# A change to a kernel

A Trainium2 kernel in raw Bass. Each change is traced through the code before it is run; then its result is given, and at the end why.

## The inputs

From the reference program:

~~~python
kernel_name = 'mk_early_fusion_d1_tok_img1024_r4_90e978'
~~~

The reference program's inputs, by name, type and shape:

~~~text
x: float32 [64, 3, 96, 96]
txt: float32 [64, 128, 256]
L0_tok_cls_token: float32 [1, 1, 256]
L0_tok_cls_pos_embedding: float32 [1, 1, 256]
L0_tok_ln1_g: float32 [768]
L0_tok_ln1_b: float32 [768]
L0_tok_W: float32 [768, 256]
L0_tok_bias: float32 [256]
L0_tok_ln2_g: float32 [256]
L0_tok_ln2_b: float32 [256]
L0_attn_W_q: float32 [256, 256]
L0_attn_W_k: float32 [256, 256]
L0_attn_W_v: float32 [256, 256]
L0_attn_W_o: float32 [256, 256]
L0_attn_W_down_kv: float32 [256, 64]
L0_attn_W_up_k: float32 [64, 256]
L0_attn_W_up_v: float32 [64, 256]
L0_ffn_ln1_w: float32 [256]
L0_ffn_ln1_b: float32 [256]
L0_ffn_ln2_w: float32 [256]
L0_ffn_ln2_b: float32 [256]
L0_ffn_attn_gate_w: float32 [256, 8]
L0_ffn_q_w: float32 [8, 256, 128]
L0_ffn_q_b: float32 [8, 128]
L0_ffn_k_w: float32 [256, 128]
L0_ffn_k_b: float32 [128]
L0_ffn_v_w: float32 [256, 128]
L0_ffn_v_b: float32 [128]
L0_ffn_o_w: float32 [8, 128, 256]
L0_ffn_o_b: float32 [8, 256]
L0_ffn_rel_table: float32 [129, 128]
L0_ffn_ff_gate_w: float32 [256, 16]
L0_ffn_ff_w1: float32 [16, 256, 128]
L0_ffn_ff_b1: float32 [16, 128]
L0_ffn_ff_w2: float32 [16, 128, 256]
L0_ffn_ff_b2: float32 [16, 256]
~~~

## The kernel

This version passes the check below. Parts that the changes do not touch are left out, as marked.

~~~python
import concourse.bass as bass
from concourse import mybir
from concourse.alu_op_type import AluOpType as ALU
from contextlib import ExitStack
F32 = mybir.dt.float32
BF16 = mybir.dt.bfloat16
U32 = mybir.dt.uint32
ACT = mybir.ActivationFunctionType
AX = mybir.AxisListType
D = 256
HALF = D // 128
PATCH, CH, GRID = 16, 3, 6
NPATCH = GRID * GRID
TXT = 128
SEQ = 1 + NPATCH + TXT
PAIR = 2 * SEQ
TT = PAIR // 3
PF = CH * PATCH * PATCH
PC = PF // 128
HEADS, HD, GROUPS = 16, 16, 4
LAT = 64
# ... lines 22 to 27 stand in the diff
SPAN = 2 * SEQ - 1
EPS = 1e-5
ARENA = 26200
SLOTS = [(0, 0, 0, 128, 0), (1, 0, 128, 64, 0), (1, 64, 138, 64, 1), (2, 0, 202, 128, 1)]
HEAD_STEPS = HEADS + 4
EXPERT_STEPS = (3, 5, 7, 9, 11, 13, 14, 15, 16, 17, 18, 19)
def spread(ap, n):
    return bass.AP(ap.tensor, ap.offset, [list(ap.ap[0]), [0, n], list(ap.ap[-1])])
def columns(ap, n):
    return bass.AP(ap.tensor, ap.offset, [list(x) for x in ap.ap] + [[0, n]])
def ends_of(ap):
    return bass.AP(ap.tensor, ap.offset + 128, [list(ap.ap[0]), [SEQ, 2], [-128, 2], [1, REM]])
def at(eng, value):
    return value if isinstance(value, int) else eng.to_reg(value)
def wait_all(eng, *pairs):
    found = [(sem, at(eng, value)) for sem, value in pairs]
    for sem, value in found:
        eng.wait_ge(sem, value)
def early_fusion(nc, t, out):
    images = t["x"].shape[0]
    pairs = images // 2
# ... lines 49 to 53 left out
    with ctx:
# ... lines 55 to 70 left out
        def sem(name):
            return ctx.enter_context(nc.semaphore(name))
        banks = [ctx.enter_context(nc.psum_tensor(f"bank{b}", [128, 512], F32)) for b in range(8)]
        S_BANKS = banks[0:2]
        PT, CT, HB, GB = banks[2], banks[3], banks[4], banks[5]
# ... lines 76 to 97 left out
        maskc = sb("maskc", [2 * REM, 2])
# ... lines 99 to 104 left out
        kw = sb("kw", [128, HALF, 128])
        kb = sb("kb", [128, 1])
        vw = sb("vw", [128, HALF, 128])
        vb = sb("vb", [128, 128])
        vbm = sb("vbm", [2 * REM, 2, 128])
# ... lines 110 to 142 left out
        x1T = within("late", [128, HALF, PAIR])
# ... lines 144 to 148 left out
        x1R = within("late", [128, HALF, 2, 2 * REM])
# ... lines 150 to 159 left out
        cts = within("late", [128, PAIR])
        ctn = within("late", [128, GROUPS, PAIR])
        kmT = within("late", [128, PAIR])
        vm = within("late", [128, 2, 2, 128])
        vmr = within("late", [2 * REM, 2, 2, 128])
        qm = within("late", [128, EA, PAIR])
        span = within("late", [128, 2, 3, SPAN])
# ... lines 167 to 194 left out
        pool_turn = sem("pool_turn")
# ... lines 196 to 214 left out
        h_free = sem("h_free")
# ... lines 216 to 219 left out
        feat_ready = sem("feat_ready")
# ... lines 221 to 233 left out
        pt_taken = sem("pt_taken")
        pv_done = sem("pv_done")
        cts_ready = sem("cts_ready")
# ... lines 237 to 243 left out
        mk_done = sem("mk_done")
        mk_act = sem("mk_act")
        mk_dve = sem("mk_dve")
        top_diff = sem("top_diff")
        top_exp = sem("top_exp")
        gates_ready = sem("gates_ready")
        gates_tran = sem("gates_tran")
        gatesT_ready = sem("gatesT_ready")
        q_done = sem("q_done")
# ... lines 253 to 259 stand in the diff
        moa_done = sem("moa_done")
        fg_done = sem("fg_done")
        fgates_ready = sem("fgates_ready")
        fg_tran = sem("fg_tran")
        fgT_ready = sem("fgT_ready")
        up_done = sem("up_done")
        relu_ready = sem("relu_ready")
        gated_ready = sem("gated_ready")
# ... lines 268 to 273 left out
        XN, TRAN, FEAT = 2, 4, 4
        UNITS = HEADS + EA
        PROJ, PACT = 11, 11
        @block.sync
        def _(sp):
            for step in range(patch_steps):
                if step:
                    sp.wait_ge(pvar, 2 * step)
                for c in range(CH):
                    sp.dma_start(xin[:, c * PATCH:(c + 1) * PATCH, :].rearrange("r p w -> r (p w)"),
                                 t["x"][step * PI:(step + 1) * PI, c].rearrange("b (g p) w -> b g (p w)", g=GRID)
                                 ).then_inc(x_in, 16)
                if step:
                    sp.wait_ge(ptok, step)
                    sp.dma_start(tokens_dram[(step - 1) * PI * NPATCH:step * PI * NPATCH, :].rearrange("(r w) d -> r (w d)", w=GRID),
                                 ytok[:, :, :].rearrange("r w d -> r (w d)")).then_inc(pst_out, 16)
            sp.wait_ge(ptok, patch_steps)
            sp.dma_start(tokens_dram[(patch_steps - 1) * PI * NPATCH:patch_steps * PI * NPATCH, :].rearrange("(r w) d -> r (w d)", w=GRID),
                         ytok[:, :, :].rearrange("r w d -> r (w d)")).then_inc(pst_out, 16)
            sp.wait_ge(cls_sum, 1)
            sp.dma_start(cls_dram[:, :], clsr[:, :]).then_inc(cls_out, 16)
            sp.wait_ge(cls_out, 16)
            sp.wait_ge(pst_out, 16 * patch_steps)
            def load(n):
                if not (isinstance(n, int) and n == 0):
                    sp.wait_ge(h_free, at(sp, n * 1))
                pieces = []
                for a in range(2):
                    pieces += [("c", a, 0, a * SEQ, 1), ("p", a, 0, a * SEQ + 1, NPATCH), ("t", a, 0, a * SEQ + 1 + NPATCH, TXT)]
                for kind, a, first, row, count in pieces:
                    while count:
# ... lines 305 to 307 left out
                            s = cls_dram[a:a + 1, :]
                        elif kind == "p":
                            s = tokens_dram[bass.ds(n * 2 * NPATCH + a * NPATCH + first, m), :]
                        else:
                            s = t["txt"].rearrange("b s d -> (b s) d")[bass.ds(n * 2 * TXT + a * TXT + first, m), :]
                        sp.dma_start(h_in[r:r + m, tile, :], s).then_inc(h_loaded, 16)
# ... lines 314 to 320 stand in the diff
                skew(n, EA - 1)
            def skew(n, e):
                r = at(sp, n * (EA // 2 * 16) + (e // 2 + 1) * 16)
                sp.wait_ge(span_out[e % 2], r)
                base = e * 3 * 128 * SPAN
                T = span_dram[:, :, :].tensor
                for slot, row, rows, q0 in ((0, 0, 128, 0), (2, 0, 128, REM), (1, 0, REM, 128), (1, 128 - REM, REM, 0)):
                    s = bass.AP(T, base + (slot * 128 + row) * SPAN + SEQ - 1 - q0, [[SPAN - 1, rows], [1, SEQ]])
                    sp.dma_start(bias[row:row + rows, e, slot, :], s).then_inc(bias_in[e], 16)
            def store(n):
                rows = out.rearrange("b s d -> (b s) d")
                r = at(sp, n * 1 + 1)
                sp.wait_ge(y_ready, r)
                sp.dma_start(rows[bass.ds(n * PAIR, PAIR), :].rearrange("(c p) d -> p c d", p=TT), resid[:, :, :]).then_inc(stored, 16)
            load(0)
            sp.wait_ge(bias_zero, 1)
            load(1)
            spans(0)
            with sp.Fori(0, pairs - 2) as n:
# ... lines 340 to 342 left out
            store(pairs - 2)
            spans(pairs - 1)
            store(pairs - 1)
            sp.wait_ge(stored, 16 * pairs)
        @block.gpsimd
        def _(pool):
# ... lines 349 to 361 left out
            def pair(n, more):
                for g in range(GROUPS):
                    if g:
                        wait_all(pool, (rsum_ready, n * GROUPS + g + 1), (rb_done, n * GROUPS + g))
                    else:
                        pool.wait_ge(rsum_ready, at(pool, n * GROUPS + 1))
                    pool.sem_inc(pool_turn, 1)
                    nc.gpsimd.tensor_copy(rsx[:, :, :].rearrange("p s (h d) -> p s h d", d=32), columns(rsum[:, :, 4 * g:4 * g + 4], 32)).then_inc(rsx_ready, 1)
                inverse_root(var_ready, rstd_ready, n * 3 + 1)
                inverse_root(var_ready, rstd_ready, n * 3 + 2)
                for k in range(HALF):
                    pool.wait_ge(feat_ready, at(pool, n * FEAT + 1 + k))
                    pool.sem_inc(pool_turn, 1)
                    nc.gpsimd.tensor_copy(x1R[:, k].rearrange("p a (b r) -> p a b r", b=2), ends_of(x1T[:, k, :])).then_inc(x1r_ready, 1)
# ... lines 376 to 385 stand in the diff
            inverse_root(avar_ready, arstd_ready, 1)
            pair(0, True)
            with pool.Fori(0, pairs - 2) as n:
                pair(n + 1, True)
            pair(pairs - 1, False)
        @block.scalar
        def _(act):
# ... lines 393 to 416 left out
            load(maskc[:], t["mask_cols"])
# ... lines 418 to 421 left out
            for k in range(HALF):
# ... lines 423 to 442 left out
            for j in range(4):
                act.dma_start(wo[32 * j:32 * j + HD, :, :],
                              t["L0_attn_W_o"].rearrange("(g j d) n -> j d g n", g=GROUPS, j=4)[j]).then_inc(wpad_in, 16)
# ... lines 446 to 458 left out
            def features(n, k, dst, gain):
                for c in range(HALF):
                    act.wait_ge(xn_tran, at(act, n * TRAN + 2 * k + c + 1))
                    nc.scalar.activation(dst[:, c, :], S_BANKS[c][:, 0:PAIR], ACT.Identity,
                                         bias=lnw[:, gain + 1, c:c + 1], scale=lnw[:, gain, c:c + 1]).then_inc(feat_ready, 1)
            def early_features(p, c):
                act.wait_ge(axn_tran, at(act, p * 2 + c + 1))
                nc.scalar.copy(xaT[:, c, :], GB[:, 0:PAIR]).then_inc(afeat_ready, 1)
            def take_queries(p):
                for g in range(GROUPS):
                    act.wait_ge(proj_done, at(act, p * PROJ + g + 1))
                    nc.scalar.copy(qT[:, g, :], (CT, PT)[g % 2][:, 0:PAIR]).then_inc(proj_act, 1)
            def take_latent(p):
                act.wait_ge(proj_done, at(act, p * PROJ + 5))
                nc.scalar.copy(latT[:, :], CT[0:LAT, 0:PAIR]).then_inc(proj_act, 1)
                nc.scalar.copy(latR[:, :, :].rearrange("p a (b r) -> p a b r", b=2), ends_of(CT[0:LAT, 0:PAIR])).then_inc(proj_act, 1)
            def take_keys(p):
                for g in range(GROUPS):
                    act.wait_ge(proj_done, at(act, p * PROJ + 6 + g))
                    nc.scalar.copy(kT[:, g, :], (PT, CT)[g % 2][:, 0:PAIR]).then_inc(proj_act, 1)
            def take_values(p):
                act.wait_ge(proj_done, at(act, p * PROJ + 10))
                nc.scalar.copy(v_main[:, :, :, 0:HD].rearrange("p a h d -> p (a h) d"), PT[:, :].rearrange("p (h d) -> p h d", d=HD)).then_inc(proj_act, 1)
            def softmax_row(n, u, parity):
                act.wait_ge(max_ready, at(act, n * UNITS + u + 1))
                for s in range(3):
                    acc = sums[:, s, u:u + 1] if u < HEADS else msum[:, u - HEADS, s:s + 1]
                    last = nc.scalar.activation(prob[:, parity, s, u % 2 * SEQ:(u % 2 + 1) * SEQ], sc[:, u % 2, s, :], ACT.Exp,
                                                bias=nmax[:, u % 2, s:s + 1], scale=1.0, accum_out=acc)
                last.then_inc(prob_ready, 1)
            def take_main(n, u):
                p, h = divmod(u, 2)
                act.wait_ge(pt_done, at(act, n * (3 * UNITS // 2) + 3 * p + h + 1))
                nc.scalar.copy(ptm[:, u % 4, :], PT[:, 0:WIDE]).then_inc(pt_taken, 1)
            def take_rem(n, p):
                act.wait_ge(pt_done, at(act, n * (3 * UNITS // 2) + 3 * p + 3))
                nc.scalar.copy(ptr[:, p % 2, :], PT[0:2 * REM, 0:WIDE]).then_inc(pt_taken, 1)
            def relu(m, e):
                if e == 0:
                    act.wait_ge(up_done, at(act, m * EF + 1))
                else:
                    wait_all(act, (up_done, m * EF + e + 1), (gated_ready, m * EF + e))
                nc.scalar.activation(hr[:, :], HB[:, 0:PAIR], ACT.Relu, bias=b1[:, e:e + 1], scale=1.0).then_inc(relu_ready, 1)
            def top_exp_step(n, k):
                act.wait_ge(top_diff, at(act, n * 2 + k + 1))
                rows = 128 if k == 0 else TT
                nc.scalar.activation(ge[0:rows, :], gd[0:rows, :], ACT.Exp).then_inc(top_exp, 1)
            def gate_rows(m):
                act.wait_ge(fg_tran, at(act, m * 2 + 1))
                nc.scalar.copy(gatesT_f[:, :], HB[0:EF, 0:PAIR]).then_inc(fgT_ready, 1)
                act.wait_ge(fg_tran, at(act, m * 2 + 2))
                nc.scalar.copy(partsT[:, :], GB[0:3 * EF, 0:PAIR]).then_inc(fgT_ready, 1)
            def latent_attention(n, m):
                e = 0
# ... lines 513 to 518 stand in the diff
                        softmax_row(n, h, (h // 2) % 2)
# ... lines 520 to 531 stand in the diff
            def mixture_of_attention(n, more):
# ... lines 533 to 544 stand in the diff
                            wait_all(act, (rel_done, n * EA + x + 1), (span_out[x % 2], n * (EA // 2 * 16) + x // 2 * 16))
                        else:
                            act.wait_ge(rel_done, at(act, n * EA + x + 1))
                        nc.scalar.copy(span[:, x % 2, :, SEQ - 1 - MAXP:SEQ + MAXP],
                                       S_BANKS[x % 2][:, 0:3 * REL].rearrange("p (s r) -> p s r", s=3)).then_inc(rel_mid, 1)
# ... lines 550 to 563 stand in the diff
                    take_queries(n + 1)
                features(n, 1, x2T, 2)
                if more:
                    take_latent(n + 1)
                top_exp_step(n, 1)
                if more:
                    take_keys(n + 1)
                    take_values(n + 1)
# ... lines 572 to 578 left out
            mixture_of_attention(0, True)
            with act.Fori(0, pairs - 2) as n:
                latent_attention(n + 1, n)
                mixture_of_attention(n + 1, True)
            latent_attention(pairs - 1, pairs - 2)
            mixture_of_attention(pairs - 1, False)
            gate_rows(pairs - 1)
            for e in range(EF):
                relu(pairs - 1, e)
        @block.vector
        def _(dve):
            count = [0]
            def link(i):
                count[0] += 1
                return i.then_inc(dve_step, 1)
# ... lines 594 to 600 left out
            nc.vector.tensor_tensor(clsr[:], clsr[:], clsp[:], ALU.add).then_inc(cls_sum, 1)
# ... lines 602 to 606 left out
            nc.vector.tensor_scalar(vbm[:, 1, :], vb[0:2 * REM, :], maskc[:, 1:2], None, ALU.mult).then_inc(setup_dve, 1)
# ... lines 608 to 612 left out
            nc.vector.tensor_copy(wlat[:, :, :], CT[:, 0:HALF * LAT].rearrange("p (k l) -> p k l", k=HALF)).then_inc(setup_dve, 1)
            xw = xin[:, :, :].rearrange("r q (g w) -> r g q w", g=GRID)
            for step in range(patch_steps):
# ... lines 616 to 623 left out
                nc.vector.tensor_scalar(pve[:, :], pmv[:, :, 1], EPS, None, ALU.add).then_inc(pvar, 1)
# ... lines 625 to 636 left out
                for w in range(GRID):
                    u = step * GRID + w
                    dve.wait_ge(pmm, u + 1)
                    nc.vector.tensor_tensor(ytok[:, w, :], (CT, PT)[u % 2][0:PR, 0:D], tbias[0:PR, :], ALU.add).then_inc(padd, 1)
# ... lines 641 to 649 left out
                nc.vector.tensor_scalar(pve[:, :], pmv[:, :, 1], EPS, None, ALU.add).then_inc(pvar, 1)
# ... lines 651 to 656 left out
                nc.vector.tensor_tensor(ytok[:], ytok[:], peb[:], ALU.add).then_inc(ptok, 1)
            def variance(x, var):
# ... lines 659 to 664 left out
                nc.vector.tensor_scalar(ve[:, :], mv[:, :, 1], EPS, None, ALU.add).then_inc(var, 1)
# ... lines 666 to 694 left out
            def scores(n, u):
                if u < 2:
                    dve.wait_ge(sc_done, at(dve, n * UNITS + u + 1))
                    if not (isinstance(n, int) and n == 0):
                        dve.wait_ge(prob_ready, at(dve, n * UNITS + u - 1))
                else:
                    wait_all(dve, (sc_done, n * UNITS + u + 1), (prob_ready, n * UNITS + u - 1))
# ... lines 702 to 709 left out
                dve.wait_ge(sc_taken, at(dve, n * UNITS + u + 1))
                nc.vector.tensor_reduce(nmax[:, u % 2, :], sc[:, u % 2], AX.X, ALU.max, negate=True).then_inc(max_ready, 1)
            def gate_hidden(m, e):
                if e >= 2:
                    wait_all(dve, (relu_ready, m * EF + e + 1), (down_done, m * EF + e - 1))
                else:
                    dve.wait_ge(relu_ready, at(dve, m * EF + e + 1))
                nc.vector.tensor_tensor(hg[:, e % 2, :], GB[:, 0:PAIR], hr[:, :], ALU.mult).then_inc(gated_ready, 1)
            def finish(m):
                dve.wait_ge(down_done, at(dve, m * EF + EF))
                link(nc.vector.tensor_tensor(resid[:, 0:2, :], ACC[0][0:TT, :].rearrange("p (c d) -> p c d", c=2), resid[:, 0:2, :], ALU.add))
                nc.vector.tensor_tensor(resid[:, 2, :], ACC[1][0:TT, 0:D], resid[:, 2, :], ALU.add).then_inc(y_ready, 1)
            def remainder_values(p):
                dve.wait_ge(proj_done, at(dve, p * PROJ + 11))
                link(nc.vector.tensor_tensor(v_rem[:, 0, :, 0:HD], CT[0:2 * REM, 0:D].rearrange("p (h d) -> p h d", d=HD), maskr[:], ALU.mult))
                nc.vector.tensor_tensor(v_rem[:, 1, :, 0:HD], CT[0:2 * REM, D:2 * D].rearrange("p (h d) -> p h d", d=HD), maskr[:], ALU.mult).then_inc(proj_dve, 1)
            def latent_attention(n, m):
                e = 0
                for h in range(HEAD_STEPS):
                    if h >= 4 and h % 4 == 0 and h <= HEADS:
                        g = h // 4 - 1
                        dve.wait_ge(prob_ready, at(dve, n * UNITS + h))
                        nc.vector.reciprocal(rsum[:, :, 4 * g:4 * g + 4], sums[:, :, 4 * g:4 * g + 4]).then_inc(rsum_ready, 1)
                    if h < HEADS:
                        scores(n, h)
                    if h >= 7 and h % 4 == 3:
                        g = (h - 7) // 4
                        wait_all(dve, (rb_done, n * GROUPS + g + 1), (cts_ready, n * (GROUPS + EA) + g + 1))
                        rb = bass.AP(CT[:, :].tensor, 0, [list(CT[:, :].ap[0]), [IMG1, 2], [1, SEQ]])
                        nc.vector.tensor_tensor(ctn[:, g, :].rearrange("p (a q) -> p a q", a=2), rb,
                                                cts[:, :].rearrange("p (a q) -> p a q", a=2), ALU.mult).then_inc(ctn_ready, 1)
                    if m is not None and h in EXPERT_STEPS:
                        gate_hidden(m, e)
                        e += 1
            def mixture_of_attention(n, m, more):
                e = len(EXPERT_STEPS)
                if m is not None:
# ... lines 747 to 749 left out
                link(nc.vector.tensor_tensor(h1[:, 0:2, :], S_BANKS[0][0:TT, :].rearrange("p (c d) -> p c d", c=2), h_in[:, 0:2, :], ALU.add))
                nc.vector.tensor_tensor(h1[:, 2, :], S_BANKS[1][0:TT, 0:D], h_in[:, 2, :], ALU.add).then_inc(h_free, 1)
                dve.wait_ge(h_free, at(dve, n * 1 + 1))
                variance(h1, var_ready)
                if m is not None:
# ... lines 755 to 759 left out
                if m is not None:
                    gate_hidden(m, e)
                    e += 1
                normalized(rstd_ready, n * 3 + 2, src, xn, xn_ready)
                if m is not None:
                    while e < EF:
                        gate_hidden(m, e)
# ... lines 767 to 787 stand in the diff
                for x in range(EA + 1):
                    if x < EA:
                        scores(n, HEADS + x)
                    if x >= 1:
                        e = x - 1
                        dve.wait_ge(prob_ready, at(dve, n * UNITS + HEADS + e + 1))
                        link(nc.vector.reciprocal(mrs[:, e, :], msum[:, e, :]))
                        linked()
                        link(nc.vector.tensor_tensor(mw[:, e, :], mrs[:, e, :], gates_a[:, :, e], ALU.mult))
                        linked()
                        for s in range(3):
                            p = prob[:, e // 2 % 2, s, e % 2 * SEQ:(e % 2 + 1) * SEQ]
                            last = nc.vector.tensor_scalar(p, p, mw[:, e, s:s + 1], None, ALU.mult)
# ... lines 801 to 806 stand in the diff
                    if more and x == 4:
                        normalized(arstd_ready, n + 2, h_in, xn, axn_ready)
                dve.wait_ge(moa_done, at(dve, n * 1 + 1))
                link(nc.vector.tensor_tensor(x2[:, 0:2, :], ACC[0][0:TT, :].rearrange("p (c d) -> p c d", c=2), src[:, 0:2, :], ALU.add))
                link(nc.vector.tensor_tensor(x2[:, 2, :], ACC[1][0:TT, 0:D], src[:, 2, :], ALU.add))
                linked()
                variance(x2, var_ready)
                if m is not None:
                    dve.wait_ge(stored, at(dve, m * 16 + 16))
                link(nc.vector.tensor_tensor(resid[:], x2[:], h1[:], ALU.add))
                normalized(rstd_ready, n * 3 + 3, x2, xn, xn_ready)
                dve.wait_ge(fg_done, at(dve, n * 1 + 1))
                link(nc.vector.tensor_copy(glog[0:TT], GB[0:TT, 0:3 * EF].rearrange("p (s e) -> p s e", s=3)))
                linked()
                link(gates_of(n, 1, TT, range(3), EF, gates_f))
                linked()
                link(nc.vector.tensor_copy(gpb[:, :, 0, :], gates_f[:]))
                linked()
                link(nc.vector.tensor_tensor(grest[:], gates_f[:], gpb[:, :, 0, :], ALU.subtract))
                linked()
                link(nc.vector.tensor_copy(gpb[:, :, 1, :], grest[:]))
                linked()
                link(nc.vector.tensor_tensor(gparts[:, :, 2, :], grest[:], gpb[:, :, 1, :], ALU.subtract))
                nc.vector.tensor_copy(gparts[:, :, 0:2, :].rearrange("p s a e -> p s (a e)"), gpb[:, :, 0:2, :].rearrange("p s a e -> p s (a e)")).then_inc(fgates_ready, 1)
                if more:
# ... lines 832 to 837 left out
            mixture_of_attention(0, None, True)
            restart()
            with dve.Fori(0, pairs - 2) as n:
                latent_attention(n + 1, n)
                mixture_of_attention(n + 1, n, True)
                restart()
            latent_attention(pairs - 1, pairs - 2)
# ... lines 845 to 849 left out
        def _(pe):
            mm = nc.tensor.matmul
# ... lines 852 to 863 left out
            pe.wait_ge(wpad_in, 16 * (HALF + 1 + 4))
# ... lines 865 to 886 left out
            def transposes(n, k):
                pe.wait_ge(xn_ready, at(pe, n * XN + k + 1))
                for c in range(HALF):
                    for j in range(3):
                        last = nc.tensor.transpose(S_BANKS[c][:, j * TT:(j + 1) * TT], xn[:, j, c * 128:(c + 1) * 128], I[0:TT, 0:TT])
                    last.then_inc(xn_tran, 1)
# ... lines 893 to 897 left out
            def project(n, part):
# ... lines 899 to 913 left out
                if part == 2:
                  taken(6)
                  for g in range(GROUPS):
                    if g >= 2:
                        taken(5 + g)
                    mm((PT, CT)[g % 2][:, 0:PAIR], wupk[:, 4 * g:4 * g + 4, :].rearrange("p h d -> p (h d)"), latT[:, :], start=True, stop=True).then_inc(proj_done, 1)
# ... lines 920 to 932 left out
            def head_scores(n, h):
# ... lines 934 to 936 left out
                if h >= 2:
                    pe.wait_ge(sc_taken, at(pe, n * UNITS + h - 1))
# ... lines 939 to 942 left out
            def tran_main(n, u):
                p, h = divmod(u, 2)
                k = n * (3 * UNITS // 2) + 3 * p + h
                ready = prob_ready if u < HEADS else mw_ready
                value = n * UNITS + u + 1 if u < HEADS else n * EA + (u - HEADS) + 1
                if u == 0:
                    pe.wait_ge(ready, at(pe, value))
                else:
                    wait_all(pe, (ready, value), (pt_taken, k))
                for s in range(3):
                    last = nc.tensor.transpose(PT[:, s * 128:(s + 1) * 128], prob[:, p % 2, s, (SEQ + REM) * h:(SEQ + REM) * h + 128], I[:])
                last.then_inc(pt_done, 1)
            def tran_rem(n, p):
                pe.wait_ge(pt_taken, at(pe, n * (3 * UNITS // 2) + 3 * p + 2))
                for s in range(3):
                    last = nc.tensor.transpose(PT[0:2 * REM, s * 128:(s + 1) * 128], prob[:, p % 2, s, 128:128 + 2 * REM], I[:])
                last.then_inc(pt_done, 1)
            def group_values(n, g):
                value = n * (3 * UNITS // 2) + 6 * g + 6
                if g:
                    wait_all(pe, (pt_taken, value), (ctn_ready, n * GROUPS + g))
                else:
                    wait_all(pe, (pt_taken, value), (proj_dve, n + 1))
                for a in range(2):
                    q0 = a * IMG1
                    for j in range(4):
                        mm(CT[32 * j:32 * j + 32, a * SEQ:(a + 1) * SEQ], v_main[:, a, 4 * g + j, :], ptm[:, j, q0:q0 + SEQ],
                           start=True, stop=False, tile_position=(0, 32 * j))
                    for j in range(4):
                        last = mm(CT[32 * j:32 * j + 32, a * SEQ:(a + 1) * SEQ], v_rem[:, a, 4 * g + j, :], ptr[:, j // 2, q0:q0 + SEQ],
                                  start=False, stop=True, tile_position=(0, 32 * j))
                last.then_inc(pv_done, 1)
            def group_divisors(n, g):
                wait_all(pe, (rsx_ready, n * GROUPS + g + 1), (cts_ready, n * (GROUPS + EA) + g + 1))
                for s in range(3):
                    last = mm(CT[:, s * 128:(s + 1) * 128], rsx[:, s, :], I[:], start=True, stop=True)
                last.then_inc(rb_done, 1)
            def out_project(n):
                pe.wait_ge(ctn_ready, at(pe, n * GROUPS + GROUPS))
                pe.wait_ge(sc_taken, at(pe, n * UNITS + HEADS))
                for j in range(3):
                    for g in range(GROUPS):
                        last = mm(S_BANKS[j // 2][0:TT, (j % 2) * D:(j % 2 + 1) * D], ctn[:, g, j * TT:(j + 1) * TT], wo[:, g, :],
                                  start=g == 0, stop=g == GROUPS - 1)
                last.then_inc(oproj_done, 1)
            def expert_up(m, e):
# ... lines 989 to 997 stand in the diff
                for j in range(3):
                    last = nc.tensor.transpose(HB[0:EF, j * TT:(j + 1) * TT], gates_f[:, j, :], I[0:TT, 0:TT])
                last.then_inc(fg_tran, 1)
                for j in range(3):
                    last = nc.tensor.transpose(GB[0:3 * EF, j * TT:(j + 1) * TT], gparts[:, j, :, :].rearrange("p a e -> p (a e)"), I[0:TT, 0:TT])
                last.then_inc(fg_tran, 1)
            def into_tiles(first, last_, lhs, rhs, seq_start):
                for j in range(3):
                    i = mm(ACC[j // 2][0:TT, (j % 2) * D:(j % 2 + 1) * D], lhs(j), rhs,
                           start=seq_start and j != 1, stop=last_, skip_group_check=True)
                return i
            def expert_down(m, e):
                if e == 0:
                    into_tiles(True, False, lambda j: gatesT_f[:, j * TT:(j + 1) * TT], b2[:, :], True)
                pe.wait_ge(gated_ready, at(pe, m * EF + e + 1))
                into_tiles(False, e == EF - 1, lambda j: hg[:, e % 2, j * TT:(j + 1) * TT], w2[:, e, :], False).then_inc(down_done, 1)
# ... lines 1014 to 1052 stand in the diff
                        for k in range(HALF):
                            last = mm(GB[:, (2 * b + a) * 128:(2 * b + a + 1) * 128], x1T[:, k, k0:k0 + 128], vw[:, k, :], start=k == 0, stop=k == 1)
                last.then_inc(mk_done, 1)
# ... lines 1056 to 1062 stand in the diff
                        last = mm(PT[row:row + rows, s * EA:(s + 1) * EA], x1T[:, k, col:col + rows], gatew[:, k, :], start=k == 0, stop=k == 1, tile_position=(0, row))
                last.then_inc(mk_done, 1)
                for e in range(EA + 1):
# ... lines 1066 to 1074 stand in the diff
                        last.then_inc(q_done, 1)
                    if e >= 1:
                        x = e - 1
                        if x >= 2:
                            wait_all(pe, (q_ready, n * EA + x + 1), (rel_mid, n * EA + x - 1))
                        else:
                            pe.wait_ge(q_ready, at(pe, n * EA + x + 1))
                        for s, row, col, rows, a in SLOTS:
# ... lines 1083 to 1089 stand in the diff
                for x in range(EA + 5):
                    if x % 2 == 0 and 4 <= x < EA + 4:
                        tran_rem(n, (HEADS + x - 4) // 2)
                    if x < EA:
                        if x < 2:
                            pe.wait_ge(rel_mid, at(pe, n * EA + EA - 1 + x))
                        else:
                            pe.wait_ge(sc_taken, at(pe, n * UNITS + HEADS + x - 1))
                        for s, row, col, rows, a in SLOTS:
# ... lines 1099 to 1109 stand in the diff
                        p = (HEADS + e) // 2
# ... lines 1111 to 1125 stand in the diff
                        e = x - 5
                        pe.wait_ge(cts_ready, at(pe, base + e + 1))
                        last = into_tiles(False, e == EA - 1, lambda j: cm[:, e % 2, j * TT:(j + 1) * TT], ow[:, e, :], False)
                last.then_inc(moa_done, 1)
                if more:
                    project(n + 1, 0)
                transposes(n, 1)
                if more:
                    project(n + 1, 1)
                pe.wait_ge(feat_ready, at(pe, n * FEAT + 4))
                for j in range(3):
                    for k in range(HALF):
                        last = mm(GB[0:TT, j * EF:(j + 1) * EF], x2T[:, k, j * TT:(j + 1) * TT], fgatew[:, k, :], start=k == 0, stop=k == 1)
                last.then_inc(fg_done, 1)
                if more:
# ... lines 1141 to 1147 left out
            mixture_of_attention(0, None, True)
            with pe.Fori(0, pairs - 2) as n:
                latent_attention(n + 1, n)
                mixture_of_attention(n + 1, n, True)
            latent_attention(pairs - 1, pairs - 2)
            mixture_of_attention(pairs - 1, pairs - 2, False)
# ... lines 1154 to 1161 stand in the diff
    import numpy as np
    f = np.float32
    c = {"ident": np.eye(128, dtype=f)}
    y, x = np.meshgrid(np.arange(GRID), np.arange(GRID), indexing="ij")
    omega = np.arange(D // 4, dtype=f) / f(D // 4 - 1)
    omega = (f(1.0) / np.power(f(10000.0), omega)).astype(f)
# ... lines 1168 to 1171 left out
    k = np.arange(SEQ, dtype=f)
    dec = np.ones((128, 3, SEQ), f)
    for s, row, col, rows, a in SLOTS:
        q = np.arange(rows) + col - a * SEQ
        q = np.clip(q, 0, SEQ - 1).astype(f)
        dec[row:row + rows, s] = np.exp(f(-0.01) * np.abs(q[:, None] - k[None])) / f(16.0)
    c["decay"] = dec
    top = (np.arange(2 * REM) < REM)
    even = (np.arange(HEADS) % 2 == 0)
# ... lines 1181 to 1203 left out
~~~

## The check

Each version is built for the chip and then run in the instruction-level simulator with its race detector on. The run must end, and the outputs must be finite and agree with the reference within bounds. A version can fail by a data race, a semaphore race, a deadlock, NaN or inf, wrong values, a read of memory that it has not written, or a refusal by the build. The simulator fills memory that was never written with NaN and refuses most reads of bytes that still belong to an earlier tile.

## Change 1, to the kernel above

~~~diff
--- before.py
+++ after.py
@@ -22,6 +22,7 @@
 EA, EF = 8, 16
 MAXP = 64
 REL = 2 * MAXP + 1
+SIDE = SEQ - 1 - MAXP
 REM = SEQ - 128
 WIDE = 384
 IMG1 = WIDE - SEQ
@@ -253,7 +254,8 @@
         q_ready = sem("q_ready")
         rel_done = sem("rel_done")
         rel_mid = sem("rel_mid")
-        span_ready = sem("span_ready")
+        rel_low = sem("rel_low")
+        rel_high = sem("rel_high")
         span_out = [sem(f"span_out{b}") for b in range(2)]
         bias_in = [sem(f"bias_in{e}") for e in range(EA)]
         mw_ready = sem("mw_ready")
@@ -314,7 +316,7 @@
                         first, row, count = first + m, row + m, count - m
             def spans(n):
                 for e in range(EA):
-                    wait_all(sp, (span_ready, n * EA + e + 1))
+                    wait_all(sp, (rel_low, n * EA + e + 1), (rel_high, n * EA + e + 1))
                     sp.dma_start(span_dram[e].rearrange("(s p) w -> p s w", p=128), span[:, e % 2, :, :]).then_inc(span_out[e % 2], 16)
                     if e >= 1:
                         skew(n, e - 1)
@@ -376,10 +378,7 @@
                 for e in range(EA):
                     pool.wait_ge(rel_mid, at(pool, n * EA + e + 1))
                     pool.sem_inc(pool_turn, 1)
-                    mid = span[:, e % 2, :, SEQ - 1 - MAXP:SEQ + MAXP]
-                    side = SEQ - 1 - MAXP
-                    nc.gpsimd.tensor_copy(span[:, e % 2, :, 0:side], columns(mid[:, :, 0], side))
-                    nc.gpsimd.tensor_copy(span[:, e % 2, :, SEQ + MAXP:SPAN], columns(mid[:, :, REL - 1], side)).then_inc(span_ready, 1)
+                    nc.gpsimd.tensor_copy(span[:, e % 2, :, SIDE + REL:SPAN], columns(span[:, e % 2, :, SIDE + REL - 1], SIDE)).then_inc(rel_high, 1)
                 if more:
                     inverse_root(avar_ready, arstd_ready, n + 2)
                 inverse_root(var_ready, rstd_ready, n * 3 + 3)
@@ -513,6 +512,12 @@
                 for h in range(HEAD_STEPS):
                     if h % 2 == 0 and h >= 4:
                         take_rem(n, (h - 4) // 2)
+                    if h >= 6 and h % 4 == 2:
+                        g = (h - 6) // 4
+                        act.wait_ge(pv_done, at(act, n * (GROUPS + EA) + g + 1))
+                        nc.scalar.copy(cts[:, :], CT[:, 0:PAIR]).then_inc(cts_ready, 1)
+                    if 2 <= h < HEADS + 2:
+                        take_main(n, h - 2)
                     if h == 2 and m is not None:
                         gate_rows(m)
                     if h < HEADS:
@@ -520,12 +525,6 @@
                     if m is not None and h in EXPERT_STEPS:
                         relu(m, e)
                         e += 1
-                    if h >= 6 and h % 4 == 2:
-                        g = (h - 6) // 4
-                        act.wait_ge(pv_done, at(act, n * (GROUPS + EA) + g + 1))
-                        nc.scalar.copy(cts[:, :], CT[:, 0:PAIR]).then_inc(cts_ready, 1)
-                    if 2 <= h < HEADS + 2:
-                        take_main(n, h - 2)
                 if m is not None:
                     for e in range(len(EXPERT_STEPS), EF):
                         relu(m, e)
@@ -533,12 +532,11 @@
                 features(n, 0, x1T, 0)
                 act.wait_ge(mk_done, at(act, n * 4 + 1))
                 nc.scalar.activation(kmT[:, :], HB[:, 0:PAIR], ACT.Identity, bias=kb[:, 0:1], scale=1.0).then_inc(mk_act, 1)
+                top_exp_step(n, 0)
                 for e in range(EA + 1):
                     if e < EA:
                         act.wait_ge(q_done, at(act, n * EA + e + 1))
                         nc.scalar.activation(qm[:, e, :], (HB, GB)[e % 2][:, 0:PAIR], ACT.Identity, bias=qbs[:, e:e + 1], scale=SCALE_Q).then_inc(q_ready, 1)
-                    if e == 2:
-                        top_exp_step(n, 0)
                     if e >= 1:
                         x = e - 1
                         if x >= 2:
@@ -550,14 +548,14 @@
                 for x in range(EA + 5):
                     if x % 2 == 0 and 4 <= x < EA + 4:
                         take_rem(n, (HEADS + x - 4) // 2)
+                    if 2 <= x < EA + 2:
+                        take_main(n, HEADS + x - 2)
+                    if x < EA:
+                        softmax_row(n, HEADS + x, x // 2 % 2)
                     if 4 <= x < EA + 4:
                         e = x - 4
                         act.wait_ge(pv_done, at(act, n * (GROUPS + EA) + GROUPS + e + 1))
                         nc.scalar.copy(cm[:, e % 2, :], (CT, HB)[e % 2][:, 0:PAIR]).then_inc(cts_ready, 1)
-                    if x < EA:
-                        softmax_row(n, HEADS + x, x // 2 % 2)
-                    if 2 <= x < EA + 2:
-                        take_main(n, HEADS + x - 2)
                     if more and x in (6, 7):
                         early_features(n + 1, x - 6)
                 if more:
@@ -767,21 +765,13 @@
                         e += 1
                     finish(m)
                 dve.wait_ge(mk_done, at(dve, n * 4 + 2))
-                nc.vector.tensor_tensor(vm[:, :, :, :].rearrange("p b a d -> p (b a) d"), GB[:, :].rearrange("p (c d) -> p c d", c=4), spread(vb[:, :], 4), ALU.add).then_inc(mk_dve, 1)
-                dve.wait_ge(mk_done, at(dve, n * 4 + 3))
-                for par in range(2):
-                    for a in range(2):
-                        last = nc.vector.scalar_tensor_tensor(out=vmr[:, par, a, :], in0=CT[0:2 * REM, a * 128:(a + 1) * 128],
-                                                              scalar=maskc[:, par:par + 1], in1=vbm[:, par, :],
-                                                              op0=ALU.mult, op1=ALU.add)
-                        if par + a < 2:
-                            link(last)
-                last.then_inc(mk_dve, 1)
-                dve.wait_ge(mk_done, at(dve, n * 4 + 4))
                 nc.vector.tensor_copy(glog[:, :, 0:EA], PT[:, 0:3 * EA].rearrange("p (s e) -> p s e", s=3)).then_inc(mk_dve, 1)
-                dve.wait_ge(mk_dve, at(dve, n * 3 + 3))
+                dve.wait_ge(mk_dve, at(dve, n * 3 + 1))
                 dve.sem_inc(vector_turn, 1)
                 gates_of(n, 0, 128, range(3), EA, gates_a).then_inc(gates_ready, 1)
+                for x in range(EA):
+                    dve.wait_ge(rel_mid, at(dve, n * EA + x + 1))
+                    nc.vector.tensor_copy(span[:, x % 2, :, 0:SIDE], columns(span[:, x % 2, :, SIDE], SIDE)).then_inc(rel_low, 1)
                 dve.wait_ge(gates_tran, at(dve, n * 1 + 1))
                 nc.vector.tensor_copy(gatesT_a[:, :].rearrange("e (a q) -> e a q", a=2),
                                       bass.AP(CT[:, :].tensor, 0, [[CT[:, :].ap[0][0], EA], [IMG1, 2], [1, SEQ]])).then_inc(gatesT_ready, 1)
@@ -801,6 +791,19 @@
                             if s < 2:
                                 link(last)
                         last.then_inc(mw_ready, 1)
+                    if x == 1:
+                        dve.wait_ge(mk_done, at(dve, n * 4 + 3))
+                        nc.vector.tensor_tensor(vm[:, :, :, :].rearrange("p b a d -> p (b a) d"), GB[:, :].rearrange("p (c d) -> p c d", c=4), spread(vb[:, :], 4), ALU.add).then_inc(mk_dve, 1)
+                    if x == 2:
+                        dve.wait_ge(mk_done, at(dve, n * 4 + 4))
+                        for par in range(2):
+                            for a in range(2):
+                                last = nc.vector.scalar_tensor_tensor(out=vmr[:, par, a, :], in0=HB[0:2 * REM, a * 128:(a + 1) * 128],
+                                                                      scalar=maskc[:, par:par + 1], in1=vbm[:, par, :],
+                                                                      op0=ALU.mult, op1=ALU.add)
+                                if par + a < 2:
+                                    link(last)
+                        last.then_inc(mk_dve, 1)
                     if more and x == 2:
                         dve.wait_ge(h_loaded, at(dve, n * LOADS + 2 * LOADS))
                         variance(h_in, avar_ready)
@@ -989,9 +992,11 @@
                 if e == 0:
                     wait_all(pe, (fgT_ready, m * 2 + 2))
                 else:
-                    wait_all(pe, (gated_ready, m * EF + e))
+                    wait_all(pe, (relu_ready, m * EF + e))
                 for k in range(HALF):
                     mm(HB[:, 0:PAIR], w1[:, e, k, :], x2T[:, k, :], start=k == 0, stop=k == 1)
+                if e:
+                    wait_all(pe, (gated_ready, m * EF + e))
                 mm(GB[:, 0:PAIR], pick[:, e, :], partsT[:, :], start=True, stop=True).then_inc(up_done, 1)
             def gate_rows(m):
                 pe.wait_ge(fgates_ready, at(pe, m + 1))
@@ -1014,39 +1019,32 @@
             def latent_attention(n, m):
                 e = 0
                 for h in range(HEAD_STEPS):
-                    if h >= 7 and h % 4 == 3:
-                        group_divisors(n, (h - 7) // 4)
                     if h % 2 == 0 and h >= 4:
                         tran_rem(n, (h - 4) // 2)
                     if h < HEADS:
                         head_scores(n, h)
-                    if h == 2 and m is not None:
-                        gate_rows(m)
-                    if m is not None and h in EXPERT_STEPS:
-                        if e:
-                            expert_down(m, e - 1)
-                        expert_up(m, e)
-                        e += 1
+                    if h >= 7 and h % 4 == 3:
+                        group_divisors(n, (h - 7) // 4)
                     if h >= 6 and h % 4 == 2:
                         group_values(n, (h - 6) // 4)
                     if 2 <= h < HEADS + 2:
                         tran_main(n, h - 2)
+                    if h == 2 and m is not None:
+                        gate_rows(m)
+                    if m is not None and h in EXPERT_STEPS:
+                        expert_up(m, e)
+                        if e:
+                            expert_down(m, e - 1)
+                        e += 1
                 if m is not None:
+                    expert_up(m, e)
                     expert_down(m, e - 1)
-                    expert_up(m, e)
                 out_project(n)
                 if m is not None:
                     for e in range(len(EXPERT_STEPS) + 1, EF):
+                        expert_up(m, e)
                         expert_down(m, e - 1)
-                        expert_up(m, e)
-                    expert_down(m, EF - 1)
-            def mixture_of_attention(n, m, more):
-                pe.wait_ge(h_free, at(pe, n * 1 + 1))
-                transposes(n, 0)
-                pe.wait_ge(feat_ready, at(pe, n * FEAT + 2))
-                for k in range(HALF):
-                    last = mm(HB[:, 0:PAIR], kw[:, k, :], x1T[:, k, :], start=k == 0, stop=k == 1)
-                last.then_inc(mk_done, 1)
+            def values(n):
                 for b in range(2):
                     for a in range(2):
                         k0 = a * SEQ + b * REM
@@ -1056,7 +1054,16 @@
                 pe.wait_ge(x1r_ready, at(pe, n * HALF + 2))
                 for a in range(2):
                     for k in range(HALF):
-                        last = mm(CT[0:2 * REM, a * 128:(a + 1) * 128], x1R[:, k, a, :], vw[:, k, :], start=k == 0, stop=k == 1)
+                        last = mm(HB[0:2 * REM, a * 128:(a + 1) * 128], x1R[:, k, a, :], vw[:, k, :], start=k == 0, stop=k == 1)
+                last.then_inc(mk_done, 1)
+            def mixture_of_attention(n, m, more):
+                pe.wait_ge(h_free, at(pe, n * 1 + 1))
+                transposes(n, 0)
+                if m is not None:
+                    expert_down(m, EF - 1)
+                pe.wait_ge(feat_ready, at(pe, n * FEAT + 2))
+                for k in range(HALF):
+                    last = mm(HB[:, 0:PAIR], kw[:, k, :], x1T[:, k, :], start=k == 0, stop=k == 1)
                 last.then_inc(mk_done, 1)
                 for s, row, col, rows, a in SLOTS:
                     for k in range(HALF):
@@ -1066,9 +1073,7 @@
                     if e < EA:
                         if e == 0:
                             pe.wait_ge(mk_act, at(pe, n * 1 + 1))
-                        elif e == 1:
-                            pe.wait_ge(mk_dve, at(pe, n * 3 + 1))
-                        else:
+                        elif e >= 2:
                             pe.wait_ge(q_ready, at(pe, n * EA + e - 1))
                         for k in range(HALF):
                             last = mm((HB, GB)[e % 2][:, 0:PAIR], qw[:, e, k, :], x1T[:, k, :], start=k == 0, stop=k == 1)
@@ -1083,7 +1088,7 @@
                             last = mm(S_BANKS[x % 2][row:row + rows, s * REL:(s + 1) * REL], qm[:, x, col:col + rows], relT[:, :],
                                       start=True, stop=True, tile_position=(0, row))
                         last.then_inc(rel_done, 1)
-                wait_all(pe, (gates_ready, n + 1), (mk_dve, n * 3 + 3))
+                pe.wait_ge(gates_ready, at(pe, n + 1))
                 for s in range(3):
                     last = nc.tensor.transpose(CT[0:EA, s * 128:(s + 1) * 128], gates_a[:, s, :], I[:])
                 last.then_inc(gates_tran, 1)
@@ -1099,11 +1104,15 @@
                             last = mm(S_BANKS[x % 2][row:row + rows, s * SEQ:(s + 1) * SEQ], qm[:, x, col:col + rows], kmT[:, a * SEQ:(a + 1) * SEQ],
                                       start=True, stop=True, tile_position=(0, row))
                         last.then_inc(sc_done, 1)
-                    if x == 1:
+                    if x == 0:
                         pe.wait_ge(gatesT_ready, at(pe, n + 1))
                         if m is not None:
                             pe.wait_ge(y_ready, at(pe, m + 1))
                         into_tiles(True, False, lambda j: gatesT_a[:, j * TT:(j + 1) * TT], ob[:, :], True)
+                    if x == 1:
+                        values(n)
+                    if 2 <= x < EA + 2:
+                        tran_main(n, HEADS + x - 2)
                     base = n * (GROUPS + EA) + GROUPS
                     if 4 <= x < EA + 4:
                         e = x - 4
@@ -1111,15 +1120,13 @@
                         if e >= 2:
                             wait_all(pe, (pt_taken, n * (3 * UNITS // 2) + 3 * p + 3), (cts_ready, base + e - 1))
                         else:
-                            pe.wait_ge(pt_taken, at(pe, n * (3 * UNITS // 2) + 3 * p + 3))
+                            wait_all(pe, (pt_taken, n * (3 * UNITS // 2) + 3 * p + 3), (mk_dve, n * 3 + 3))
                         for a in range(2):
                             q0 = a * IMG1
                             bank = (CT, HB)[e % 2]
                             mm(bank[:, a * SEQ:(a + 1) * SEQ], vm[:, e % 2, a, :], ptm[:, e % 4, q0:q0 + SEQ], start=True, stop=False)
                             last = mm(bank[:, a * SEQ:(a + 1) * SEQ], vmr[:, e % 2, a, :], ptr[:, p % 2, q0:q0 + SEQ], start=False, stop=True)
                         last.then_inc(pv_done, 1)
-                    if 2 <= x < EA + 2:
-                        tran_main(n, HEADS + x - 2)
                     if more and x in (6, 7):
                         early_transposes(n + 1, x - 6)
                     if x >= 5:
@@ -1154,8 +1161,8 @@
             gate_rows(pairs - 1)
             expert_up(pairs - 1, 0)
             for e in range(1, EF):
+                expert_up(pairs - 1, e)
                 expert_down(pairs - 1, e - 1)
-                expert_up(pairs - 1, e)
             expert_down(pairs - 1, EF - 1)
 LOADS = 16 * 8
 def constants():
~~~

### Trace

1. Hunks in order.
 - `SIDE = SEQ - 1 - MAXP` is new.
 - `span_ready` becomes `rel_low` and `rel_high`; `spans` waits for both.
 - GpSimd keeps only the high side copy of `span`.
 - ScalarE `latent_attention`: the `cts` copy and `take_main` move ahead of `gate_rows`, `softmax_row` and `relu`.
 - ScalarE mixture: `top_exp_step(n, 0)` moves ahead of the query loop; `take_main` and `softmax_row` move ahead of the `cm` copy.
 - VectorE: `glog` comes first (`mk_dve` 1), then eight low copies; `vm` moves to x == 1 from GB, `vmr` to x == 2 from HB instead of CT.
 - TensorE: `expert_up(e)` writes HB after `relu_ready` and GB after `gated_ready`; up(e) precedes down(e-1).
 - TensorE: step order changes in both phases, `values(n)` moves to x == 1, down(EF-1) follows `transposes(n, 0)`, the ACC seed moves to x == 0, and several `mk_dve` waits change.

2. Span arithmetic. SEQ = 1+36+128 = 165, SIDE = 100, REL = 129, SPAN = 329. The middle is 100:229. Low is 0:100 with source column 100. High is 229:329 with source column 228. Both widths are 100, and `columns` appends `[0, 100]` to partition × 3. Every byte of the slot has a writer.

3. Span ordering. Can a low write hit a slot that the DMA still reads? It waits for `rel_mid >= n*8+x+1`. ScalarE raises that after waiting for `span_out[x % 2]`; at x = 6 the printed value is n*64+48, three DMAs of that slot. Each DMA waits for low and high, so ScalarE cannot overwrite columns 100 or 228 while a side copy reads them. Low and high touch disjoint columns. The branch for x < 2 is partly left out, but the side copies inherit the ordering of the middle write. `bias` DMAs now also follow VectorE's `rel_low`, which comes after the previous pair's score reads.

4. Do the eight low copies close a cycle? For x = 2: ScalarE needs the slot 0 DMA, which needs low 1 and high 1, both earlier. VectorE reaches the copies after `gates_of`, which needs top_diff/top_exp. ScalarE now serves `top_exp_step` before any query. VectorE reaches top_diff after `mk_done` 2, which TensorE posts with the gate matmuls before the query loop. ScalarE's preceding `kmT` needs only `mk_done` 1. The path is open. At x = 7 the same chain uses `rel_low` 6, and the later `gates_tran` wait follows all eight.

5. Expert pipeline. up(e) overwrites HB after `relu_ready m*16+e`, which means relu(e-1) has finished reading. GB holds until `gated_ready m*16+e`. `up_done` rises on the GB matmul, after the HB ones. relu(e) still waits for `gated_ready e` before reusing `hr`. For `hg`: gate_hidden(e) needs down(e-2) done. TensorE issues up(1), down(0), up(2), down(1). up(2) needs gate_hidden(1), which has no `down_done` wait. up(3) needs gate_hidden(2), which needs down(0), already issued. up(15) needs gate_hidden(14), needing down(12), issued after up(13). No cycle.

6. The postponed down(15). `transposes(n, 0)` waits for `xn_ready`; the printed VectorE code normalizes before its final `while e < EF` gates, and gate_hidden(15) needs only `down_done` 14. `finish` then waits for 16, and TensorE issues down(15) before it waits for `feat_ready`. Its `gated_ready` 16 wait also proves that HB and GB were read before kw and q1 write them. With m None the setup uses of GB are partly left out; the first projections depend on the early features read from GB.

7. Latent order. Take h = 6. TensorE: tran_rem(1), scores(6), group_values(0), tran_main(4). ScalarE: take_rem(1), `cts` copy after `pv_done`, take_main(4), softmax 6. group_values needs `pt_taken` 6, which take_rem(1) supplies. take_main(4) overwrites `ptm[0]`, which group_values(0) reads; the `cts` wait comes first and closes that. At h = 7 divisors need `cts_ready` 1 and `rsx_ready` 1, whose `rsum` came at h = 4. At h = 18 `pt_taken` 24 comes from take_rem(7); at h = 19 VectorE waits for divisors that precede the expert. At h = 2, take_main(0) and tran_main(0) both precede gate_rows on their own engines.

8. Probability slots. softmax(h) at even h reuses the slot of pair (h-4)/2. `take_rem` on ScalarE waits for that transpose first, and it still precedes softmax. Odd h follows the same even step. In the mixture, x = 0 to 3 reuse heads 12 to 15, transposed by h = 18.

9. Banks of the moved values. q7 used GB and q6 used HB. The rel step for x = 7 waits for `q_ready n*8+8`, so both have been read before `values(n)` at x == 1. `mk_done` then counts kmT 1, gates 2, vm 3, vmr 4, matching VectorE's waits 2, 3, 4. x1R is covered by the retained `x1r_ready` wait. HB is written by PV e = 1 at x = 5; does that overtake the `vmr` read? TensorE waits for `mk_dve n*3+3` at both e = 0 and e = 1, where glog, vm and vmr are the three increments. Early transposes into GB at x = 6 come later still. `vmr` has one PSUM input, one SBUF tensor and a pointer scalar, all starting at partition 0, so it is legal.

10. Lost waits. q1 no longer waits for `mk_dve`; GB has no vm data at that time, and step 6 covers its previous reader. Gate transposes into CT no longer wait for vmr, which has left CT; earlier `ctn` reads are ordered by `out_project`'s `ctn_ready`. PV e = 0 into CT follows `gatesT_ready`, awaited at x == 0. PT's gate logits are read before any `mw_ready`, which tran_main(16) awaits. The ACC seed keeps its `y_ready` wait.

11. Mixture steps. x = 1: VectorE posts mw 1, then waits for values, which TensorE issues without needing VectorE's later work. x = 2: tran_main(16) needs mw 1 and `pt_taken` 24; ScalarE takes it before softmax 18, whose scores TensorE has already issued. x = 4: tran_rem(8), scores, tran_main(18) with k = 27, then PV 0 with 27; take_rem(8) supplies 27. take_main(18) writes `ptm[2]` while PV 0 reads `ptm[0]`. At x = 6, take_main(20) writes `ptm[0]`, after the PV 0 completion awaited at ScalarE's x = 4. `cm[e % 2]` is rewritten after PV e, which TensorE issues behind the down projection of e-2; the Trainium skill's TensorE page says matmuls complete in program order. x = 11 and 12 drain with `cts_ready`.

12. VectorE links. The three vmr `link` increments move inside the same pair, before later `linked()` calls; helper bodies are left out, but the count is unchanged per pair.

13. Weighing. No fault found. The riskiest new access is PV e = 1 writing HB after `vmr` now reads it there, closed by `(mk_dve, n * 3 + 3)`. A second risky pair is take_main against group_values, closed by the earlier `pv_done` wait. Residual risk lies in the omitted setup and wait lines. The forecast is a pass.

Verdict before the run: it passes the check (chance of passing: 85 in 100).

### Result

The version passed the check.

## Why change 1 passed

A near version failed with a data race:

~~~text
PsumBankConflict: PSUM bank conflict (core 0): Activation READ(bank0) and the earlier DVE READ(bank0) both use PSUM bank 0, partitions 0-31, and nothing orders them: the earlier instruction is DVE instruction #314 and engine Activation is only synchronized with DVE instructions through #301.
Prior Instruction I-2550 : DVE TensorCopy out=[dt.float32@arena_set+16925:[[26200, 128], [329, 3], [1, 100]]] in=[dt.float32@bank0_set+128:[[512, 128], [129, 3], [0, 100]]]  update:S[rel_side]++1
Current Instruction I-963 : ACT TensorCopy wait:S[rel_done]>=1 out=[dt.float32@arena_set+16796:[[26200, 128], [329, 3], [1, 129]]] in=[dt.float32@bank0_set:[[512, 128], [1, 387]]]  update:S[rel_mid]++1
~~~

From that version to this one (the hunks that bear on the fault; one other is left out):

~~~diff
--- before.py
+++ after.py
@@ -316,5 +317,5 @@
             def spans(n):
                 for e in range(EA):
-                    wait_all(sp, (rel_mid, n * EA + e + 1), (rel_side, n * EA + e + 1))
+                    wait_all(sp, (rel_low, n * EA + e + 1), (rel_high, n * EA + e + 1))
                     sp.dma_start(span_dram[e].rearrange("(s p) w -> p s w", p=128), span[:, e % 2, :, :]).then_inc(span_out[e % 2], 16)
                     if e >= 1:
@@ -375,4 +376,8 @@
                     pool.sem_inc(pool_turn, 1)
                     nc.gpsimd.tensor_copy(x1R[:, k].rearrange("p a (b r) -> p a b r", b=2), ends_of(x1T[:, k, :])).then_inc(x1r_ready, 1)
+                for e in range(EA):
+                    pool.wait_ge(rel_mid, at(pool, n * EA + e + 1))
+                    pool.sem_inc(pool_turn, 1)
+                    nc.gpsimd.tensor_copy(span[:, e % 2, :, SIDE + REL:SPAN], columns(span[:, e % 2, :, SIDE + REL - 1], SIDE)).then_inc(rel_high, 1)
                 if more:
                     inverse_root(avar_ready, arstd_ready, n + 2)
@@ -766,14 +771,6 @@
                 gates_of(n, 0, 128, range(3), EA, gates_a).then_inc(gates_ready, 1)
                 for x in range(EA):
-                    if x >= 2:
-                        wait_all(dve, (rel_done, n * EA + x + 1), (span_out[x % 2], n * (EA // 2 * 16) + x // 2 * 16))
-                    else:
-                        dve.wait_ge(rel_done, at(dve, n * EA + x + 1))
-                    for r, place in ((0, 0), (REL - 1, SEQ + MAXP)):
-                        first = S_BANKS[x % 2][:, 0:3 * REL].rearrange("p (s r) -> p s r", s=3)[:, :, r]
-                        last = nc.vector.tensor_copy(span[:, x % 2, :, place:place + SIDE], columns(first, SIDE))
-                        if r == 0:
-                            link(last)
-                    last.then_inc(rel_side, 1)
+                    dve.wait_ge(rel_mid, at(dve, n * EA + x + 1))
+                    nc.vector.tensor_copy(span[:, x % 2, :, 0:SIDE], columns(span[:, x % 2, :, SIDE], SIDE)).then_inc(rel_low, 1)
                 dve.wait_ge(gates_tran, at(dve, n * 1 + 1))
                 nc.vector.tensor_copy(gatesT_a[:, :].rearrange("e (a q) -> e a q", a=2),
@@ -1085,5 +1082,5 @@
                         x = e - 1
                         if x >= 2:
-                            wait_all(pe, (q_ready, n * EA + x + 1), (rel_mid, n * EA + x - 1), (rel_side, n * EA + x - 1))
+                            wait_all(pe, (q_ready, n * EA + x + 1), (rel_mid, n * EA + x - 1))
                         else:
                             pe.wait_ge(q_ready, at(pe, n * EA + x + 1))
@@ -1101,5 +1098,5 @@
                     if x < EA:
                         if x < 2:
-                            wait_all(pe, (rel_mid, n * EA + EA - 1 + x), (rel_side, n * EA + EA - 1 + x))
+                            pe.wait_ge(rel_mid, at(pe, n * EA + EA - 1 + x))
                         else:
                             pe.wait_ge(sc_taken, at(pe, n * UNITS + HEADS + x - 1))
~~~

The place that could most easily have broken is the reading of the relation scores out of `S_BANKS[x % 2]`. Here only ScalarE reads them, in the middle copy that raises `rel_mid`. VectorE then waits with `dve.wait_ge(rel_mid, at(dve, n * EA + x + 1))` and copies from `span[:, x % 2, :, SIDE]`. GpSimd waits on the same semaphore and copies from column `SIDE + REL - 1`. Both sources are in SBUF.

In the near version VectorE waited for `rel_done` and read `S_BANKS` itself. ScalarE waited for `rel_done` too, and nothing ordered the two. The message names the pair for x = 0: DVE I-2550 reads bank 0 from offset 128, and ACT I-963 reads 387 columns from offset 0. The rule is the message's, and the Trainium skill's PSUM page agrees: two engines in one bank and quadrant collide, reads against reads included. The near version was not run on a chip.

With one reader left, `rel_mid` alone frees a bank: TensorE waits for `n * EA + x - 1` in the relation loop and `n * EA + EA - 1 + x` before the scores. `spans` waits for `rel_low` and `rel_high`, each raised after the middle copy, so the DMA sees all 329 columns.

The trace in hindsight. The forecast was right. Step 3 comes nearest: it orders both side copies in `span`. It argues only about SBUF columns, though; no step asks which engines read `S_BANKS`, the risk the near version shows.

Step 3 is false in "The branch for x < 2 is partly left out": its wait is printed, `act.wait_ge(rel_done, at(act, n * EA + x + 1))`, with no `span_out`. What is unprinted is how the score lines tie the last span DMAs to the next pair.

Steps 6 and 12 also rest on left-out lines, as they say. The pass settles, in the simulator, step 3's slot reuse, step 6's setup use of GB and step 12's link count. The other recounted values hold: 48 at x = 6, `pt_taken` 6, 24 and 27, `mk_dve` 3.

To carry over. When copies out of a PSUM bank are split over two engines, check that a wait orders even their reads of the same bank and quadrant, or that the second engine reads the first one's SBUF result behind its semaphore.
